# A change to a kernel

A Trainium2 kernel in Tile for eight cores. Each change is traced through the code before it is run; then its result is given, and at the end why.

## The inputs

From the reference program:

~~~python
kernel_name = 'mk_cond_resid_d1_seqx_r4_355262'
_drawn_inputs = setup_float32
def setup_float32(seed: int=0):
    np.random.seed(seed)
    _w = jnp.asarray
    def _rec_inputs():
        import jax
        import jax.numpy as jnp
        _rk = jax.random.key(0)
        x = -0.000125 + 0.9999 * jax.random.normal(jax.random.fold_in(_rk, 1), (8, 512, 256), jnp.float32)
        _lenS = 512 - jax.random.randint(jax.random.fold_in(_rk, 7), (8,), 0, max(1, 512 // 4) + 1, jnp.int32)
        _lenS2 = 512 - jax.random.randint(jax.random.fold_in(_rk, 8), (8,), 0, max(1, 512 // 4) + 1, jnp.int32)
        cond_1024 = -0.00493535 + 1.00056 * jax.random.normal(jax.random.fold_in(_rk, 11), (8, 256), jnp.float32)
        return (x, cond_1024)
    x, cond_1024 = _rec_inputs()
    def _L0_cond_setup():
        import jax, jax.numpy as jnp
        import numpy as np
        import math
        N, T, D, H = (64, 128, 256, 256)
        def lstm_forward(x, h0, Wx, Wh, b):
            Hd = h0.shape[1]
            xW = jnp.einsum('ntd,dg->ntg', x, Wx) + b
            c0 = jnp.zeros_like(h0)
            def step(carry, xw_t):
                prev_h, prev_c = carry
                a = xw_t + prev_h @ Wh
                i = jax.nn.sigmoid(a[:, :Hd])
                f = jax.nn.sigmoid(a[:, Hd:2 * Hd])
                o = jax.nn.sigmoid(a[:, 2 * Hd:3 * Hd])
                g = jnp.tanh(a[:, 3 * Hd:])
                next_c = f * prev_c + i * g
                next_h = o * jnp.tanh(next_c)
                return ((next_h, next_c), next_h)
            (_, _), hs = jax.lax.scan(step, (h0, c0), jnp.swapaxes(xW, 0, 1))
            return jnp.swapaxes(hs, 0, 1)
        key = jax.random.key(0)
        k1, k2, k3, k4 = jax.random.split(key, 4)
        x = jax.random.normal(k1, (N, T, D), dtype=jnp.float32)
        h0 = jax.random.normal(k2, (N, H), dtype=jnp.float32)
        Wx = jax.random.normal(k3, (D, 4 * H), dtype=jnp.float32) / math.sqrt(D)
        Wh = jax.random.normal(k4, (H, 4 * H), dtype=jnp.float32) / math.sqrt(H)
        b = jnp.zeros((4 * H,), dtype=jnp.float32)
        return {'x': x, 'h0': h0, 'Wx': Wx, 'Wh': Wh, 'b': b}
    _L0_cond_all = _L0_cond_setup()
    _L0_cond_in = {k: v for k, v in _L0_cond_all.items() if k in ('Wx', 'Wh', 'b')}
    del _L0_cond_all
    return {'x': x, 'cond_1024': cond_1024, 'L0_cond_Wx': _L0_cond_in['Wx'], 'L0_cond_Wh': _L0_cond_in['Wh'], 'L0_cond_b': _L0_cond_in['b']}
def setup_float32(seed=0):
    import zlib
    import numpy as np
    out = dict(_drawn_inputs(seed))
    spreads = {'L0_cond_b': (0.0, 0.1)}
    factors = {}
    for name, (base, spread) in spreads.items():
        noise = np.random.default_rng([zlib.crc32(name.encode()), seed]).standard_normal(out[name].shape)
        drawn = base * np.exp(spread * noise) if base else spread * noise
        out[name] = jnp.asarray(drawn.astype(out[name].dtype))
    for name, factor in factors.items():
        out[name] = (out[name] * factor).astype(out[name].dtype)
    return out
def setup_inputs():
    return {k: jnp.asarray(v).astype(jnp.bfloat16) for k, v in setup_float32(0).items()}
~~~

## The kernel

This version passes the check below.

~~~python
from contextlib import ExitStack
from concourse import bass, mybir
from concourse.masks import make_identity
ACT = mybir.ActivationFunctionType
ALU = mybir.AluOpType
AX = mybir.AxisListType
BF = mybir.dt.bfloat16
F32 = mybir.dt.float32
I32 = mybir.dt.int32
T, D, H = 512, 256, 256
L = 8
C = T // L
NS = 2
CS = C // NS
W = 16
P = 2
TOL = 2.0 ** -8
SLOTS = [2, 3, 0, 1, 6, 7, 4, 5]
GROUPS = [("f", 0, 2), ("ig", 2, 6), ("o", 6, 8)]
CORES = [list(range(8))]
def input_shard_spec():
    return {
        "x": (("core_a", "core_b", "hbm"), None, None),
        "cond_1024": (("core_a", "core_b", "hbm"), None),
    }
def kernel(tc, ins, outs):
    nc = tc.nc
    x, h0, wx_d, wh_d, b_d = (
        ins["x"], ins["cond_1024"], ins["L0_cond_Wx"], ins["L0_cond_Wh"], ins["L0_cond_b"])
    out = outs[0]
    with ExitStack() as es:
        sb = es.enter_context(tc.sbuf_pool(name="sb", bufs=1))
        wk = es.enter_context(tc.sbuf_pool(name="wk", bufs=2))
        ps = es.enter_context(tc.psum_pool(name="ps", bufs=1))
        def bank(tag, shape, dt=F32):
            return ps.tile(shape, dt, tag=tag, name=tag)
        bias = sb.tile([128, 128], BF, name="bias")
        wx = sb.tile([128, 2, 4 * H], BF, name="wx")
        wh = sb.tile([128, 2, 4 * H], BF, name="wh")
        xo = sb.tile([128, L // 2, D], BF, name="xo")
        xv = x.rearrange("o (k m s) d -> m (o k) s d", m=L // 2, s=2)
        wxv = wx_d.rearrange("(kk p) g -> p kk g", p=128)
        whv = wh_d.rearrange("(kk p) g -> p kk g", p=128)
        def load_w(dst, src, a):
            nc.sync.dma_start(out=dst[:, :, 512 * a:512 * a + 512], in_=src[:, :, 512 * a:512 * a + 512])
        def load_x(m):
            nc.sync.dma_start(out=xo[:, m, :], in_=xv[m])
        nc.vector.memset(bias[:], 0.0)
        nc.scalar.dma_start(out=bias[0:8, :], in_=b_d.rearrange("(j p) -> j p", p=128))
        load_w(wx, wxv, 1)
        load_x(3)
        load_w(wx, wxv, 0)
        load_x(0)
        load_w(wh, whv, 1)
        load_w(wh, whv, 0)
        load_x(1)
        load_x(2)
        hb = [sb.tile([128, 2, C], BF, name=f"h{i}") for i in range(2)]
        cb = [sb.tile([128, 2, C], F32, name=f"c{i}") for i in range(2)]
        cm = [sb.tile([128, 2, C], F32, name=f"m{i}") for i in range(2)]
        hist = sb.tile([128, 2, L, C], BF, name="hist")
        xt = sb.tile([128, 2, L, C], BF, name="xt")
        h0t = sb.tile([128, 2], BF, name="h0t")
        n0 = -(-(W + P) // L)
        q0 = (-W - P) // L
        s0 = (-W - P) % L
        assert s0 == L - 2 and P == 2 and n0 == -q0 <= CS
        es.enter_context(tc.manual_schedule(engines={
            mybir.EngineType.PE, mybir.EngineType.Activation, mybir.EngineType.DVE, mybir.EngineType.Pool}))
        zero = sb.tile([128, 512], BF, name="zero")
        nc.vector.memset(zero[:], 0.0)
        ident = sb.tile([128, 128], BF, name="ident")
        make_identity(nc, ident[:])
        nc.gpsimd.dma_start(out=bias[8:10, :], in_=h0.rearrange("o (j p) -> (o j) p", p=128))
        ones = sb.tile([128, 1], F32, name="ones")
        nc.gpsimd.memset(ones[:], 1.0)
        for i in range(2):
            nc.gpsimd.memset(cb[i][:, :, 0:n0], 0.0)
        nc.gpsimd.memset(hist[:], 0.0)
        warm = sb.tile([128, 1], F32, name="warm")
        nc.scalar.activation(warm[:], zero[:, 0:1], ACT.Sigmoid)
        perm = sb.tile([128, 128], BF, name="perm")
        nc.vector.tensor_copy(perm[:].rearrange("p (s k) -> p s k", s=2),
                              ident[:].rearrange("p (k s) -> p s k", s=2))
        ind = sb.tile([128, 8, 2 * C], BF, name="ind")
        for pair in range(4):
            j = SLOTS[2 * pair]
            nc.vector.tensor_scalar(ind[:, 2 * pair:2 * pair + 2, :],
                                    ident[:, j:j + 2].unsqueeze(2).to_broadcast([128, 2, 2 * C]),
                                    2.0 if j >= 6 else 1.0, None, ALU.mult)
        nc.vector.tensor_scalar(wx[:, :, 768:1024], wx[:, :, 768:1024], 2.0, None, ALU.mult)
        def spin(pz, stop=True):
            nc.tensor.matmul(pz[:], zero[:, 0:128], zero[:], start=True, stop=stop, skip_group_check=True)
        def transpose_x(m):
            px = bank("b7", [128, 2, 128])
            for kk in range(2):
                nc.tensor.matmul(px[:, kk], xo[:, m, 128 * kk:128 * kk + 128], perm[:], start=True, stop=True)
            return px
        def xt_of(m):
            return xt[:, :, 2 * m:2 * m + 2, :].rearrange("p a s k -> p a (s k)")
        PRE = {"g": (4, 0, 2, 0), "i": (2, 0, 2, 1), "f": (0, 1, 2, 2), "o": (6, 1, 2, 6)}
        pp = {}
        for _ in range(1):
            spin(bank("b4", [128, 512]))
        for name, (slot, p0, p1, bk) in PRE.items():
            pz = bank(f"b{bk}", [128, 512])
            spin(pz, stop=False)
            pp[name] = pz[:, 0:2 * (p1 - p0) * C].rearrange("p (a s k) -> p a s k", a=2, k=C)
        sg = {name: sb.tile([128, 2, p1 - p0, C], BF, name=f"p{name}") for name, (slot, p0, p1, bk) in PRE.items()}
        cols = [slice(max(n0, CS * st), CS * st + CS) for st in range(NS)]
        src = [slice(c.start - n0, c.stop - n0) for c in cols]
        def pre_bias(name):
            slot, p0, p1, bk = PRE[name]
            nc.tensor.matmul(pp[name].rearrange("p a s k -> p (a s k)"), bias[:], ind[:, slot:slot + 2, 0:(p1 - p0) * C],
                             start=False, stop=False, skip_group_check=True)
        def pre_mm(name, st):
            slot, p0, p1, bk = PRE[name]
            for i in range(2):
                j = SLOTS[slot + i]
                for kk in range(2):
                    nc.tensor.matmul(pp[name][:, i, :, src[st]], wx[:, kk, 128 * j:128 * j + 128],
                                     xt[:, kk, s0 + p0:s0 + p1, src[st]], start=False, stop=i == 1 and kk == 1,
                                     skip_group_check=True)
        def pre_act(name, st):
            nc.scalar.activation(sg[name][:, :, :, src[st]], pp[name][:, :, :, src[st]], ACT.Sigmoid)
        pre_bias("g")
        for kk in range(2):
            px = bank(f"b{4 + kk}", [128, 128])
            nc.tensor.matmul(px[:], xo[:, 3, 128 * kk:128 * kk + 128], perm[:], start=True, stop=True)
            (nc.vector.tensor_copy if kk else nc.scalar.copy)(xt_of(3)[:, kk], px[:])
        pre_bias("i")
        pre_bias("f")
        pre_bias("o")
        pre_mm("g", 0)
        pre_act("g", 0)
        pre_mm("i", 0)
        pre_act("i", 0)
        pre_mm("f", 0)
        pre_act("f", 0)
        px = transpose_x(0)
        nc.scalar.copy(xt_of(0), px[:])
        pre_mm("o", 0)
        pre_act("o", 0)
        ph = bank("b7", [128, 2])
        nc.tensor.matmul(ph[:], bias[:], ident[:, 8:10], start=True, stop=True)
        pre_mm("g", 1)
        pre_act("g", 1)
        pre_mm("i", 1)
        pre_act("i", 1)
        pre_mm("f", 1)
        pre_mm("o", 1)
        pu = sb.tile([128, 2, P, C], BF, name="pu")
        pv = sb.tile([128, 2, C], BF, name="pv")
        pth = sb.tile([128, 2, C], BF, name="pth")
        def pre_u(st):
            nc.vector.scalar_tensor_tensor(pu[:, :, :, src[st]], sg["g"][:, :, :, src[st]], -0.5,
                                           sg["i"][:, :, :, src[st]], ALU.add, ALU.mult)
        def pre_v(st):
            nc.vector.tensor_tensor(pv[:, :, src[st]], sg["f"][:, :, 0, src[st]], pu[:, :, 0, src[st]], ALU.mult)
        def pre_c(st):
            nc.vector.tensor_tensor(cb[0][:, :, cols[st]], pu[:, :, 1, src[st]], pv[:, :, src[st]], ALU.add)
        def pre_h(st):
            nc.scalar.activation(pth[:, :, cols[st]], cb[0][:, :, cols[st]], ACT.Tanh, scale=2.0)
            nc.vector.tensor_tensor(hb[0][:, :, cols[st]], sg["o"][:, :, 0, src[st]], pth[:, :, cols[st]], ALU.mult)
        pre_u(0)
        pre_v(0)
        nc.vector.tensor_scalar(wh[:, :, 768:1024], wh[:, :, 768:1024], 2.0, None, ALU.mult)
        pre_c(0)
        nc.vector.tensor_copy(h0t[:], ph[:])
        for i in range(2):
            nc.gpsimd.tensor_copy(hb[i][:, :, 0:n0], h0t[:].unsqueeze(2).to_broadcast([128, 2, n0]))
        pre_u(1)
        pre_h(0)
        pre_act("f", 1)
        pre_act("o", 1)
        pre_v(1)
        pre_c(1)
        pre_h(1)
        class Gates:
            def __init__(self, par, s, q):
                self.par, self.s, self.q, self.lo = par, s, q, max(0, -q)
                self.p = {}
            def inject(self, gi):
                name, g0, g1 = GROUPS[gi]
                p = bank(f"b{3 * self.par + gi}", [128, g1 - g0, C])
                lo = self.lo
                nc.tensor.matmul(p[:, :, lo:], bias[:], ind[:, g0:g1, lo:C], start=True, stop=False, skip_group_check=True)
                for slot in range(g0, g1):
                    j = SLOTS[slot]
                    for kk in range(2):
                        nc.tensor.matmul(p[:, slot - g0, lo:], wx[:, kk, 128 * j:128 * j + 128],
                                         xt[:, kk, self.s, lo + self.q:C + self.q], start=False, stop=False,
                                         skip_group_check=True)
                self.p[gi] = p
        class Step:
            def __init__(self, gates, st, a, e, h_in, h_out, c_in, c_out):
                self.g, self.st, self.a, self.e = gates, st, max(a, gates.lo), e
                self.h_in, self.h_out, self.c_in, self.c_out = h_in, h_out, c_in, c_out
                self.n = self.e - self.a
                self.cap = e - a
                self.sig = {}
            def mm(self, gi):
                name, g0, g1 = GROUPS[gi]
                for slot in range(g0, g1):
                    j = SLOTS[slot]
                    for kk in range(2):
                        nc.tensor.matmul(self.g.p[gi][:, slot - g0, self.a:self.e], wh[:, kk, 128 * j:128 * j + 128],
                                         self.h_in[:, kk, self.a:self.e], start=False,
                                         stop=slot == g1 - 1 and kk == 1, skip_group_check=True)
            def tmp(self, name, k):
                return wk.tile([128, k, self.cap], F32, name=f"{name}{self.st}_{self.cap}")[:, :, 0:self.n]
            def act(self, gi):
                name, g0, g1 = GROUPS[gi]
                self.sig[name] = self.tmp(f"s{name}", g1 - g0)
                nc.scalar.activation(self.sig[name], self.g.p[gi][:, :, self.a:self.e], ACT.Sigmoid)
            def v(self):
                self.vt = self.tmp("v", 2)
                nc.vector.tensor_tensor(self.vt, self.sig["f"], self.c_in[:, :, self.a:self.e], ALU.mult)
            def u(self):
                self.ut = self.tmp("u", 2)
                ig = self.sig["ig"]
                nc.vector.scalar_tensor_tensor(self.ut, ig[:, 2:4], -0.5, ig[:, 0:2], ALU.add, ALU.mult)
            def c(self):
                nc.vector.tensor_tensor(self.c_out[:, :, self.a:self.e], self.ut, self.vt, ALU.add)
            def tanh(self):
                self.th = pth2[:, :, self.st, 0:self.n] if self.cap == CS else self.tmp("th", 2)
                nc.scalar.activation(self.th, self.c_out[:, :, self.a:self.e], ACT.Tanh, scale=2.0)
            def h(self):
                nc.vector.tensor_tensor(self.h_out[:, :, self.a:self.e], self.sig["o"], self.th, ALU.mult)
        pth2 = bank("b6", [128, 2, NS, CS])
        hs, cs = hb[W % 2], cb[W % 2]
        cf = cm[(L - 1) % 2]
        gates = [Gates((w + 1) % 2, (w - W) % L, min(0, (w - W) // L)) for w in range(W + L)]
        def step(w, st):
            a, e = CS * st, CS * st + CS
            if w < W:
                return Step(gates[w], st, a, e, hb[w % 2], hb[(w + 1) % 2], cb[w % 2], cb[(w + 1) % 2])
            s = w - W
            return Step(gates[w], st, a, e, hs if s == 0 else hist[:, :, s - 1, :], hist[:, :, s, :],
                        cs if s == 0 else cm[(s - 1) % 2], cm[s % 2])
        def period(w, sa, sb, prev):
            for gi in range(3):
                sa.mm(gi)
            sa.act(0)
            sa.v()
            sa.act(1)
            sa.u()
            if prev is not None:
                prev.tanh()
            sa.act(2)
            if prev is not None:
                prev.h()
            sa.c()
            if w + 1 < W + L:
                for gi in range(3):
                    gates[w + 1].inject(gi)
            sa.tanh()
            sa.h()
            for gi in range(3):
                sb.mm(gi)
            sb.act(0)
            sb.v()
            sb.act(1)
            sb.u()
            sb.act(2)
            sb.c()
        ymine = sb.tile([128, L // 2, D], BF, name="ymine")
        ybig = sb.tile([128, 8, L // 2, D], BF, name="ybig")
        ov = out.rearrange("b (k s) d -> s k b d", s=L)
        def out_mm(m, tags):
            w = D // len(tags)
            po = [bank(t, [128, w]) for t in tags]
            for i, p in enumerate(po):
                nc.tensor.matmul(p[:], perm[:], xo[:, m, w * i:w * i + w], start=True, stop=False)
            for kk in range(2):
                p = po[kk * len(po) // 2]
                at = 128 * kk % w
                nc.tensor.matmul(p[:, at:at + 128], hist[:, kk, 2 * m:2 * m + 2, :], ident[:], start=False,
                                 stop=at + 128 == w)
            return po
        def broadcast(cc, sem, dst, src):
            inc = cc.remote_dma_broadcast_einops(dst, src, remote_sem=sem, repeat="R p f -> S p R f")
            cc.wait_inc(sem, inc, acquire=[dst])
        def send_store(cc, sem, m, r0, r1, last=False):
            broadcast(cc, sem, ybig[r0:r1, :, m, :], ymine[r0:r1, m, :])
            if not last:
                store(m, r0, r1)
        def store(m, r0, r1):
            for s2 in range(2):
                p0, p1 = max(r0, C * s2), min(r1, C * s2 + C)
                if p0 < p1:
                    nc.sync.dma_start(out=ov[2 * m + s2, p0 - C * s2:p1 - C * s2], in_=ybig[p0:p1, :, m, :])
        dd = sb.tile([128, 2, 2, C - 1], F32, name="dd")
        mx = sb.tile([128, 3], F32, name="mx")
        flags = sb.tile([128, 3], F32, name="flags")
        allflags = sb.tile([128, 8, 3], F32, name="allflags")
        bad = sb.tile([1, 1], I32, name="bad")
        def diff_h(a, e):
            nc.vector.tensor_tensor(dd[:, 1, :, a:e], hist[:, :, L - 1, a:e], hs[:, :, a + 1:e + 1], ALU.subtract)
        def diff_c():
            nc.vector.tensor_tensor(dd[:, 0], cf[:, :, 0:C - 1], cs[:, :, 1:C], ALU.subtract)
        def far(i):
            part = [dd[:, 0], dd[:, 1, :, 0:CS], dd[:, 1, :, CS:]][i]
            nc.vector.tensor_reduce(mx[:, i:i + 1], part, AX.XY, ALU.max, apply_absolute_value=True)
        def set_flags():
            nc.vector.tensor_scalar(flags[:], mx[:], TOL, None, ALU.is_gt)
        def any_bad():
            pf = bank("b0", [1, 24])
            nc.tensor.matmul(pf[:], ones[:], allflags[:].rearrange("p r f -> p (r f)"), start=True, stop=True)
            nc.vector.tensor_reduce(bad[:], pf[:], AX.X, ALU.max)
            return nc.values_load(bad[0:1, 0:1], min_val=0, max_val=128)
        for gi in range(3):
            gates[0].inject(gi)
        UNITS = {1: (0, 128, 0), 2: (0, C, 1), 3: (C, 128, 2), 4: (0, C, 3), 5: (C, 128, 4), 6: (0, C, 5)}
        with tc.collective(replica_groups=CORES, shared_outs=[ybig[:], allflags[:]], sems=9) as cc:
            prev = None
            for w in range(W + L):
                sa, sb_ = step(w, 0), step(w, 1)
                period(w, sa, sb_, prev)
                prev = sb_
                if w < 2:
                    px = transpose_x(1 + w)
                    nc.scalar.copy(xt_of(1 + w), px[:])
                s = w - 1 - W
                if s in UNITS:
                    r0, r1, sem = UNITS[s]
                    m = s // 2
                    (po,) = out_mm(m, ["b7"])
                    nc.scalar.copy(ymine[r0:r1, m, :], po[r0:r1, :])
                    send_store(cc, cc.sems[sem], m, r0, r1)
            m = L // 2 - 1
            (po,) = out_mm(m, ["b3"])
            nc.vector.tensor_copy(ymine[C:C + CS, m, :], po[C:C + CS, :])
            prev.tanh()
            send_store(cc, cc.sems[6], m, C, C + CS)
            prev.h()
            po = out_mm(m, ["b4", "b5"])
            nc.vector.tensor_copy(ymine[C + CS:, m, 0:128], po[0][C + CS:, :])
            nc.scalar.copy(ymine[C + CS:, m, 128:256], po[1][C + CS:, :])
            send_store(cc, cc.sems[7], m, C + CS, 128, last=True)
            diff_c()
            diff_h(0, CS)
            diff_h(CS, C - 1)
            for i in range(3):
                far(i)
            set_flags()
            broadcast(cc, cc.sems[8], allflags[:], flags[:])
        store(m, C + CS, 128)
        nbad = any_bad()
        hw = hb[(W + 1) % 2]
        def rounds(n):
            with tc.For_i(0, n, 1):
                nc.vector.tensor_copy(hs[:, :, 1:], hist[:, :, L - 1, 0:C - 1])
                nc.vector.tensor_copy(cs[:, :, 1:], cf[:, :, 0:C - 1])
                nc.vector.tensor_copy(hw[:], hs[:])
                nc.vector.tensor_copy(cf[:], cs[:])
                with tc.For_i(0, L, 1) as s:
                    g = Gates(0, bass.ds(s, 1), 0)
                    one = Step(g, 0, 0, C, hw, hw, cf, cf)
                    for gi in range(3):
                        g.inject(gi)
                        one.mm(gi)
                        one.act(gi)
                    one.v()
                    one.u()
                    one.c()
                    one.tanh()
                    one.h()
                    nc.vector.tensor_copy(hist[:, :, bass.ds(s, 1), :], hw[:].unsqueeze(2))
        with tc.If(nbad > 0):
            rounds(2)
            diff_c()
            diff_h(0, C - 1)
            for i in range(3):
                far(i)
            set_flags()
            with tc.collective(replica_groups=CORES, shared_outs=[allflags[:]], sems=1) as cc:
                broadcast(cc, cc.sems[0], allflags[:], flags[:])
            still = any_bad()
            with tc.If(still > 0):
                rounds(C - 1)
            yall = sb.tile([C, 8, L, D], BF, name="yall")
            yone = sb.tile([C, L, D], BF, name="yone")
            for s in range(L):
                m, s2 = divmod(s, 2)
                (po,) = out_mm(m, ["b7"])
                nc.scalar.copy(yone[:, s, :], po[C * s2:C * s2 + C, :])
            with tc.collective(replica_groups=CORES, shared_outs=[yall[:]], sems=1) as cc:
                broadcast(cc, cc.sems[0], yall[:].rearrange("p r s d -> p r (s d)"), yone[:].rearrange("p s d -> p (s d)"))
            nc.sync.dma_start(out=out.rearrange("b (k s) d -> k b (s d)", s=L), in_=yall[:].rearrange("p r s d -> p r (s d)"))
~~~

## The check

Each version is built for the chip and then run in the instruction-level simulator with its race detector on. The run must end, and the outputs must be finite and agree with the reference within bounds. A version can fail by a data race, a semaphore race, a deadlock, NaN or inf, wrong values, a read of memory that it has not written, or a refusal by the build. The simulator fills memory that was never written with NaN and refuses most reads of bytes that still belong to an earlier tile. Tile gives a tile its slot at its first write; tiles of one tag take their slots in the order in which the code first writes them, while other ready work may be reordered; a deadlock over slots is found when the kernel is built. The race detector takes semaphore waits and drains, with what follows from them, as order. Queue order serves between TensorE's matmuls and transposes, except in the row-tile case below; on another engine it does not order a compute instruction's write after an earlier compute instruction's read, whatever the distance. It also counts as data races, when nothing orders them, two engines on one PSUM bank and 32-partition quadrant, reads included; two matmuls from different row tiles of one tiling mode into one bank and quadrant; and two Pool instructions in which different Q7 cores both read or both write the same 16 partitions, the cores being counted from each operand's start partition. A wait on an engine's compute instruction covers its earlier compute instructions. Most reads of SBUF or PSUM bytes last written under another tensor's name are refused, padding included.

## Change 1, to the kernel above

~~~diff
--- before.py
+++ after.py
@@ -76,12 +76,13 @@
         nc.gpsimd.memset(ones[:], 1.0)
         for i in range(2):
             nc.gpsimd.memset(cb[i][:, :, 0:n0], 0.0)
-        nc.gpsimd.memset(hist[:], 0.0)
         warm = sb.tile([128, 1], F32, name="warm")
         nc.scalar.activation(warm[:], zero[:, 0:1], ACT.Sigmoid)
-        perm = sb.tile([128, 128], BF, name="perm")
-        nc.vector.tensor_copy(perm[:].rearrange("p (s k) -> p s k", s=2),
+        perm3 = sb.tile([128, 3 * C], BF, name="perm3")
+        perm = perm3[:, 0:128]
+        nc.vector.tensor_copy(perm.rearrange("p (s k) -> p s k", s=2),
                               ident[:].rearrange("p (k s) -> p s k", s=2))
+        nc.gpsimd.tensor_copy(perm3[:, 128:], perm3[:, 0:C])
         ind = sb.tile([128, 8, 2 * C], BF, name="ind")
         for pair in range(4):
             j = SLOTS[2 * pair]
@@ -94,7 +95,7 @@
         def transpose_x(m):
             px = bank("b7", [128, 2, 128])
             for kk in range(2):
-                nc.tensor.matmul(px[:, kk], xo[:, m, 128 * kk:128 * kk + 128], perm[:], start=True, stop=True)
+                nc.tensor.matmul(px[:, kk], xo[:, m, 128 * kk:128 * kk + 128], perm, start=True, stop=True)
             return px
         def xt_of(m):
             return xt[:, :, 2 * m:2 * m + 2, :].rearrange("p a s k -> p a (s k)")
@@ -126,7 +127,7 @@
         pre_bias("g")
         for kk in range(2):
             px = bank(f"b{4 + kk}", [128, 128])
-            nc.tensor.matmul(px[:], xo[:, 3, 128 * kk:128 * kk + 128], perm[:], start=True, stop=True)
+            nc.tensor.matmul(px[:], xo[:, 3, 128 * kk:128 * kk + 128], perm, start=True, stop=True)
             (nc.vector.tensor_copy if kk else nc.scalar.copy)(xt_of(3)[:, kk], px[:])
         pre_bias("i")
         pre_bias("f")
@@ -141,14 +142,14 @@
         nc.scalar.copy(xt_of(0), px[:])
         pre_mm("o", 0)
         pre_act("o", 0)
-        ph = bank("b7", [128, 2])
-        nc.tensor.matmul(ph[:], bias[:], ident[:, 8:10], start=True, stop=True)
         pre_mm("g", 1)
         pre_act("g", 1)
         pre_mm("i", 1)
         pre_act("i", 1)
         pre_mm("f", 1)
         pre_mm("o", 1)
+        ph = bank("b7", [128, 2])
+        nc.tensor.matmul(ph[:], bias[:], ident[:, 8:10], start=True, stop=True)
         pu = sb.tile([128, 2, P, C], BF, name="pu")
         pv = sb.tile([128, 2, C], BF, name="pv")
         pth = sb.tile([128, 2, C], BF, name="pth")
@@ -159,23 +160,29 @@
             nc.vector.tensor_tensor(pv[:, :, src[st]], sg["f"][:, :, 0, src[st]], pu[:, :, 0, src[st]], ALU.mult)
         def pre_c(st):
             nc.vector.tensor_tensor(cb[0][:, :, cols[st]], pu[:, :, 1, src[st]], pv[:, :, src[st]], ALU.add)
-        def pre_h(st):
-            nc.scalar.activation(pth[:, :, cols[st]], cb[0][:, :, cols[st]], ACT.Tanh, scale=2.0)
-            nc.vector.tensor_tensor(hb[0][:, :, cols[st]], sg["o"][:, :, 0, src[st]], pth[:, :, cols[st]], ALU.mult)
+        class Pre:
+            def __init__(self, st):
+                self.st = st
+            def tanh(self):
+                c = cols[self.st]
+                nc.scalar.activation(pth[:, :, c], cb[0][:, :, c], ACT.Tanh, scale=2.0)
+            def h(self):
+                c = cols[self.st]
+                nc.vector.tensor_tensor(hb[0][:, :, c], sg["o"][:, :, 0, src[self.st]], pth[:, :, c], ALU.mult)
         pre_u(0)
         pre_v(0)
+        pre_c(0)
         nc.vector.tensor_scalar(wh[:, :, 768:1024], wh[:, :, 768:1024], 2.0, None, ALU.mult)
-        pre_c(0)
+        pre_u(1)
+        Pre(0).tanh()
+        Pre(0).h()
         nc.vector.tensor_copy(h0t[:], ph[:])
         for i in range(2):
             nc.gpsimd.tensor_copy(hb[i][:, :, 0:n0], h0t[:].unsqueeze(2).to_broadcast([128, 2, n0]))
-        pre_u(1)
-        pre_h(0)
         pre_act("f", 1)
         pre_act("o", 1)
         pre_v(1)
         pre_c(1)
-        pre_h(1)
         class Gates:
             def __init__(self, par, s, q):
                 self.par, self.s, self.q, self.lo = par, s, q, max(0, -q)
@@ -238,18 +245,18 @@
             s = w - W
             return Step(gates[w], st, a, e, hs if s == 0 else hist[:, :, s - 1, :], hist[:, :, s, :],
                         cs if s == 0 else cm[(s - 1) % 2], cm[s % 2])
-        def period(w, sa, sb, prev):
+        def period(w, sa, sb, prev, later):
             for gi in range(3):
                 sa.mm(gi)
             sa.act(0)
             sa.v()
             sa.act(1)
             sa.u()
-            if prev is not None:
-                prev.tanh()
+            prev.tanh()
             sa.act(2)
-            if prev is not None:
-                prev.h()
+            for go in later:
+                go()
+            prev.h()
             sa.c()
             if w + 1 < W + L:
                 for gi in range(3):
@@ -264,32 +271,32 @@
             sb.u()
             sb.act(2)
             sb.c()
-        ymine = sb.tile([128, L // 2, D], BF, name="ymine")
-        ybig = sb.tile([128, 8, L // 2, D], BF, name="ybig")
+        ymine = sb.tile([128, L, D], BF, name="ymine")
+        ybig = sb.tile([128, 8, L, D], BF, name="ybig")
         ov = out.rearrange("b (k s) d -> s k b d", s=L)
-        def out_mm(m, tags):
+        def out_mm(s, tags):
             w = D // len(tags)
             po = [bank(t, [128, w]) for t in tags]
+            m, s2 = divmod(s, 2)
             for i, p in enumerate(po):
-                nc.tensor.matmul(p[:], perm[:], xo[:, m, w * i:w * i + w], start=True, stop=False)
+                nc.tensor.matmul(p[:], perm3[:, C * (1 - s2):C * (1 - s2) + 128], xo[:, m, w * i:w * i + w],
+                                 start=True, stop=False)
             for kk in range(2):
                 p = po[kk * len(po) // 2]
                 at = 128 * kk % w
-                nc.tensor.matmul(p[:, at:at + 128], hist[:, kk, 2 * m:2 * m + 2, :], ident[:], start=False,
+                nc.tensor.matmul(p[:, at:at + 128], hist[:, kk, s - 1:s + 1, :], ident[:], start=False,
                                  stop=at + 128 == w)
             return po
         def broadcast(cc, sem, dst, src):
             inc = cc.remote_dma_broadcast_einops(dst, src, remote_sem=sem, repeat="R p f -> S p R f")
             cc.wait_inc(sem, inc, acquire=[dst])
-        def send_store(cc, sem, m, r0, r1, last=False):
-            broadcast(cc, sem, ybig[r0:r1, :, m, :], ymine[r0:r1, m, :])
-            if not last:
-                store(m, r0, r1)
-        def store(m, r0, r1):
-            for s2 in range(2):
-                p0, p1 = max(r0, C * s2), min(r1, C * s2 + C)
-                if p0 < p1:
-                    nc.sync.dma_start(out=ov[2 * m + s2, p0 - C * s2:p1 - C * s2], in_=ybig[p0:p1, :, m, :])
+        def send(cc, sem, s, r0, r1):
+            broadcast(cc, sem, ybig[r0:r1, :, s, :], ymine[r0:r1, s, :])
+        def store(s, r0, r1):
+            if r0 < C:
+                nc.sync.dma_start(out=ov[s - 1, r0:C], in_=ybig[r0:C, :, s, :])
+                r0 = C
+            nc.sync.dma_start(out=ov[s, r0 - C:r1 - C], in_=ybig[r0:r1, :, s, :])
         dd = sb.tile([128, 2, 2, C - 1], F32, name="dd")
         mx = sb.tile([128, 3], F32, name="mx")
         flags = sb.tile([128, 3], F32, name="flags")
@@ -311,33 +318,41 @@
             return nc.values_load(bad[0:1, 0:1], min_val=0, max_val=128)
         for gi in range(3):
             gates[0].inject(gi)
-        UNITS = {1: (0, 128, 0), 2: (0, C, 1), 3: (C, 128, 2), 4: (0, C, 3), 5: (C, 128, 4), 6: (0, C, 5)}
+        UNITS = {1: (0, 0), 2: (C, 1), 3: (C, 2), 4: (C, 3), 5: (C, 4), 6: (C, 5)}
         with tc.collective(replica_groups=CORES, shared_outs=[ybig[:], allflags[:]], sems=9) as cc:
-            prev = None
+            prev = Pre(1)
+            later = []
             for w in range(W + L):
                 sa, sb_ = step(w, 0), step(w, 1)
-                period(w, sa, sb_, prev)
+                period(w, sa, sb_, prev, later)
                 prev = sb_
+                later = []
                 if w < 2:
                     px = transpose_x(1 + w)
                     nc.scalar.copy(xt_of(1 + w), px[:])
                 s = w - 1 - W
                 if s in UNITS:
-                    r0, r1, sem = UNITS[s]
-                    m = s // 2
-                    (po,) = out_mm(m, ["b7"])
-                    nc.scalar.copy(ymine[r0:r1, m, :], po[r0:r1, :])
-                    send_store(cc, cc.sems[sem], m, r0, r1)
-            m = L // 2 - 1
-            (po,) = out_mm(m, ["b3"])
-            nc.vector.tensor_copy(ymine[C:C + CS, m, :], po[C:C + CS, :])
+                    r0, sem = UNITS[s]
+                    (po,) = out_mm(s, ["b7"])
+                    def go(po=po, r0=r0, s=s, sem=sem):
+                        nc.scalar.copy(ymine[r0:, s, :], po[r0:, :])
+                        send(cc, cc.sems[sem], s, r0, 128)
+                        store(s, r0, 128)
+                    if s < 5:
+                        later.append(go)
+                    else:
+                        go()
+            s = L - 1
+            (po,) = out_mm(s, ["b3"])
+            nc.vector.tensor_copy(ymine[C:C + CS, s, :], po[C:C + CS, :])
             prev.tanh()
-            send_store(cc, cc.sems[6], m, C, C + CS)
+            send(cc, cc.sems[6], s, C, C + CS)
+            store(s, C, C + CS)
             prev.h()
-            po = out_mm(m, ["b4", "b5"])
-            nc.vector.tensor_copy(ymine[C + CS:, m, 0:128], po[0][C + CS:, :])
-            nc.scalar.copy(ymine[C + CS:, m, 128:256], po[1][C + CS:, :])
-            send_store(cc, cc.sems[7], m, C + CS, 128, last=True)
+            po = out_mm(s, ["b4", "b5"])
+            nc.vector.tensor_copy(ymine[C + CS:, s, 0:128], po[0][C + CS:, :])
+            nc.scalar.copy(ymine[C + CS:, s, 128:256], po[1][C + CS:, :])
+            send(cc, cc.sems[7], s, C + CS, 128)
             diff_c()
             diff_h(0, CS)
             diff_h(CS, C - 1)
@@ -345,7 +360,7 @@
                 far(i)
             set_flags()
             broadcast(cc, cc.sems[8], allflags[:], flags[:])
-        store(m, C + CS, 128)
+        store(L - 1, C + CS, 128)
         nbad = any_bad()
         hw = hb[(W + 1) % 2]
         def rounds(n):
@@ -381,10 +396,10 @@
                 rounds(C - 1)
             yall = sb.tile([C, 8, L, D], BF, name="yall")
             yone = sb.tile([C, L, D], BF, name="yone")
-            for s in range(L):
-                m, s2 = divmod(s, 2)
-                (po,) = out_mm(m, ["b7"])
-                nc.scalar.copy(yone[:, s, :], po[C * s2:C * s2 + C, :])
+            for s in range(1, L, 2):
+                (po,) = out_mm(s, ["b7"])
+                for s2 in range(2):
+                    nc.scalar.copy(yone[:, s - 1 + s2, :], po[C * s2:C * s2 + C, :])
             with tc.collective(replica_groups=CORES, shared_outs=[yall[:]], sems=1) as cc:
                 broadcast(cc, cc.sems[0], yall[:].rearrange("p r s d -> p r (s d)"), yone[:].rearrange("p s d -> p (s d)"))
             nc.sync.dma_start(out=out.rearrange("b (k s) d -> k b (s d)", s=L), in_=yall[:].rearrange("p r s d -> p r (s d)"))
~~~

### Trace

1. The hunks in order.
 - Hunk 1: the Pool memset of `hist` goes. `perm` becomes a view of `perm3` [128, 192] BF, and a Pool copy fills columns 128:192 from 0:64.
 - Hunks 2 and 3: `perm[:]` becomes `perm` as the moving operand of the transposes.
 - Hunk 4: `ph` (bank b7) moves behind `pre_mm("o", 1)`.
 - Hunk 5: `pre_h` becomes class `Pre`. `pre_c(0)`, `pre_u(1)` and `Pre(0)` move up, and `pre_h(1)` goes.
 - Hunk 6: `period` takes `later` and always calls `prev`.
 - Hunk 7: `ymine` and `ybig` are indexed by `s` (8 slots instead of 4). `out_mm(s)` reads `hist[:, kk, s - 1:s + 1, :]` and a 128-wide window of `perm3`. `send` and `store` are split.
 - Hunk 8: `UNITS` changes, copies and sends for s < 5 are deferred, and the tail is rewritten for s = 7.
 - Hunks 9 and 10: the last store is renamed, and the repair path loops over s = 1, 3, 5, 7.

2. `perm3`. DVE writes columns 0:128 and Pool copies 0:64 into 128:192. Tile orders DVE before Pool through the tile's access history, and PE readers of 64:192 after both. Both Pool operands are SBUF and start at partition 0, so each Q7 core handles its own 16 partitions. The read and written columns are disjoint. The operands are legal.

3. Does the window give the right residual? For odd s, `s2 = 1` and the window is `perm3[:, 0:128]`: even rows of the pair, then odd rows, matching `hist[s-1:s+1]`. For s = 2, `s2 = 0` and the window is columns 64:192: odd rows, then even rows. Output partitions 64:128 hold the residual for row s = 2 plus `hist` slot 2, which is right.

 Partitions 0:64 mix residual slot 3 with `hist` slot 1. `UNITS[2] = (C, 1)` copies only `po[64:]`, so that half is discarded. For s = 1, r0 = 0 and both halves are right. This closes on r0.

4. Stores. For s = 1, r0 = 0: `ov[0, 0:64]` comes from `ybig[0:64, :, 1]`, then `ov[1, 0:64]` from partitions 64:128. For s = 2 to 6 only `ov[s, 0:64]` is stored. For s = 7, the ranges 64:96 and 96:128 give `ov[7, 0:32]` and `ov[7, 32:64]`. Every output row is covered once. Semaphores 0 to 8 are each used by one broadcast, out of `sems=9`.

5. The preamble. W + P = 18 gives n0 = 3, so `cols` is 3:32 and 32:64. `Pre(0)` writes `hb[0]` columns 3:32, and the Pool copy fills 0:3. `gates[0]` has q = -2 and lo = 2, so `sa` of w = 0 reads columns 2:32, all written.

 `Pre(1)` runs as `prev` in period 0. Its `h()` writes columns 32:64 before `sb.mm` reads them. `sb.v` reads `cb[0]` columns 32:64, written by `pre_c(1)`.

 Could the new order deadlock? On ScalarE, `Pre(0).tanh` needs `pre_c(0)`, which needs only the st = 0 activations. `pre_u(1)` on DVE needs `pre_act("g", 1)` and `pre_act("i", 1)`, both ahead of that tanh. Then `pre_act("f", 1)` releases `pre_v(1)`. No cycle appears.

6. PSUM tags. b7 holds `px` of `transpose_x(0)`, then `ph`, then `px` of w = 0 and w = 1. `ph` is read by DVE before period 0, so its slot comes free. b6 holds `pp["o"]`, last read by `pre_act("o", 1)`. `pth2` is first written in period 0 by `sa.tanh`, later on the same queue, and Tile supplies the wait.

 Deferred copies: s = 1 is computed after w = 18 and copied in period 19, before `out_mm(2)` at the end of period 19. s = 4 is copied in period 22, before `out_mm(5)`. s = 5 and s = 6 copy at once. No b7 tile meets an uncopied predecessor.

7. Space. `ybig` grows from 16384 to 32768 bytes, `ymine` by 2048 and `perm3` by 128. `yall` takes 32768 and the weights 8192. The visible total is near 100 KiB against about 208 KiB, so it fits.

8. Without `nc.gpsimd.memset(hist[:], 0.0)`, is every `hist` byte written before its first read? In the main loop, `out_mm(s)` follows period w = W + 1 + s. At s = 1 (w = 18), slot 0 was finished in period 17. Slot 1 got columns 0:32 from `sa.h` in period 17 and columns 32:64 from `prev.h` in period 18. So slots 0:2 are whole. At s = 6 (w = 23), slots 5 and 6 are whole in the same way. The recurrence reads columns per half, each after its `h`. The loop closes.

9. The tail. After w = 23, `sa.h` has written `hist[:, :, 7, 0:32]`. In `period`, `sb` ends with `sb.act(2)` and `sb.c()`, and its `tanh` and `h` wait for the next caller. Then:
 - `(po,) = out_mm(s, ["b3"])` with s = 7
 - `prev.tanh()`
 - `prev.h()`, which writes `hist[:, :, 7, 32:64]`

 The `out_mm` matmul takes `hist[:, kk, 6:8, :]` as stationary: 128 columns, namely slot 6 columns 0:64 and slot 7 columns 0:64. Slot 7 columns 32:64 have had no writer: slot 7 is written only by step 23, and its second half only by the later `prev.h()`. `rounds`, the other writer, comes after the collective. Tile orders that later write after this read, so no reordering can fill the bytes first.

10. Does the early read matter, since only `po[C:C + CS]` is copied? A matmul computes `lhsT.T @ rhs`, as the Trainium skill states on the TensorE page, so unwritten stationary columns 96:128 reach only output partitions 96:128. Partitions 64:96 stay clean, and no copy takes 96:128 of this `po`. The outputs themselves would therefore be finite and right.

 The instruction nevertheless reads 32 unwritten columns for each kk, and the simulator holds NaN there. It writes NaN into b3 partitions 96:128. The removed memset supplied zeros for exactly this early read. The check lists a read of unwritten memory as a way to fail and names no exception for a result that is not used.

11. Remaining places. The b4/b5 `out_mm(7)` follows `prev.h()`, so slot 7 is whole. `diff_h` also comes later. The repair path calls `out_mm` for odd s with `hist` complete and splits the two halves correctly at partitions 0 and 64.

12. Weighing. Indexing, slot order, semaphores and space all close. One fault stands, certain on every schedule: the b3 matmul for s = 7 reads `hist[:, kk, 7, 32:64]` before its first writer. The forecast is a refusal as a read of unwritten memory; the same event could instead be reported as NaN in b3. The unread partitions leave a small chance of passing.

Verdict before the run: it reads memory that it has not written, or goes out of bounds (chance of passing: 14 in 100).

### Result

The version read memory that it had not written, or went out of bounds.

~~~text
concourse.bass_interp.WorkerFailure: Worker process crashed during simulation: 1 (exit code 1), 2 (exit code 1), 3 (exit code 1), 4 (exit code 1), 5 (exit code 1), 6 (exit code 1), 7 (exit code 1), 8 (exit code 1)
Worker 1 raised RuntimeError: Attempt to read data for sbuf tensor hist_123 (id: 16) accessed memory that's partially uninitialized
(The other workers' errors are in this exception's `raised`, and on stderr.)
~~~

## Trying a fix

Steps 9 and 10 found this fault. The message's `hist_123` is `hist`; its partially uninitialized bytes are slot 7, columns 32:64, in the b3 matmul. A preset of only that half, where the removed memset stood, supplies them and keeps the send before `prev.h()`.

~~~diff
--- before.py
+++ after.py
@@ -77,4 +77,5 @@
         for i in range(2):
             nc.gpsimd.memset(cb[i][:, :, 0:n0], 0.0)
+        nc.gpsimd.memset(hist[:, :, L - 1, CS:], 0.0)
         warm = sb.tile([128, 1], F32, name="warm")
         nc.scalar.activation(warm[:], zero[:, 0:1], ACT.Sigmoid)
~~~

The memset covers both kk halves of slot 7, columns 32:64, so the early b3 matmul reads zeros there and real values elsewhere. Only partitions 64:96 of `po` are copied. Tile orders the memset before that matmul and before the later `prev.h()` write. No space is added. The remaining risk is a fault in the deferred copies or the reordered preamble that the crash hid; it looks small. Chance of passing: 88 in 100.

The patched version passed the check.

The run confirms that presetting `hist[:, :, L - 1, CS:]` is enough for the check; the patched version was not run on a chip. It cures the fault for the check and leaves the copied outputs as they were. It takes back a small part of what the change removed, 64 of the memset's 1024 columns. Untested: cutting the b3 stationary operand to its first 96 columns would need no preset.

## Why change 1 failed

The check fails most reads of unwritten memory, this matmul's among them, even where the result is dropped; the check's text lists such a read as a way to fail, and the message applies it. Before the change, `nc.gpsimd.memset(hist[:], 0.0)` covered the same early read, then written `2 * m:2 * m + 2` with m = 3. On a chip no harm should follow (not run), since the unwritten stationary columns reach only output partitions that no copy takes.

On a chip. Only the checker objects to this; by the code and the pages no harm to the result on a chip follows (not run).

The trace in hindsight. The forecast was right. Step 9 decided it, with step 10 showing why the values would still be fine. Step 8 holds. Step 10 is too narrow in saying that the memset supplied zeros for "exactly this early read": in the earlier kernel `out_mm` at s = 2, 4 and 6 also read slot s + 1 before its columns 32:64 were written. The result settles step 12's doubt between a refused read and NaN: the read itself was refused, so the NaN that step 10 puts into b3 was never written. The patched version passed with that half slot alone preset, so the risks weighed in steps 2 to 8 hid no second fault that the check finds. Step 7's "near 100 KiB" is a rough estimate and decided nothing.

To carry over. When a change removes a memset, list every read of that buffer and name, for each byte, a writer that comes before the read. Look hardest at operands wider than the part used later, such as a matmul's stationary slice issued before its second half is written.
